# A change to a kernel

A Trainium2 kernel in Tile for eight cores. Each change is traced through the code before it is run; then its result is given, and at the end why.

## The inputs

From the reference program:

~~~python
kernel_name = 'mk_conv_seq_d2_conv_nchw512_r4_beae93'
~~~

The reference program's inputs, by name, type and shape, before any split over the cores:

~~~text
x: bfloat16 [16, 128, 32, 32]
L0_conv_norm_w: bfloat16 [128]
L0_conv_norm_b: bfloat16 [128]
L0_conv_qkv_w: bfloat16 [384, 128]
L0_conv_qkv_b: bfloat16 [384]
L0_conv_proj_w: bfloat16 [128, 128]
L0_conv_proj_b: bfloat16 [128]
L1_conv_norm1_w: bfloat16 [1, 128, 1, 1]
L1_conv_conv_w: bfloat16 [128, 128]
L1_conv_conv_b: bfloat16 [128]
L1_conv_norm2_w: bfloat16 [1, 128, 1, 1]
L1_conv_ffn_w1: bfloat16 [512, 128]
L1_conv_ffn_b1: bfloat16 [512]
L1_conv_ffn_w2: bfloat16 [128, 512]
L1_conv_ffn_b2: bfloat16 [128]
~~~

## The kernel

This version passes the check below.

~~~python
import concourse.bass as bass
import concourse.tile as tile
from concourse import mybir
from concourse.libnrt import (
    PhysicalAddress,
    get_dma_mask_from_physical,
    logical_to_physical_core_id,
)
F32 = mybir.dt.float32
BF16 = mybir.dt.bfloat16
I32 = mybir.dt.int32
ACTF = mybir.ActivationFunctionType
ALU = mybir.AluOpType
ET = mybir.EngineType
C = 128
L = 1024
NIMG = 2
BLOCKS = [(0, 0, 512), (0, 512, 512), (1, 0, 256), (1, 512, 512), (1, 256, 256)]
NB = len(BLOCKS)
NMID = 3
MCOLS = [sum(w for _, _, w in BLOCKS[:b]) for b in range(NMID + 1)]
PIECES = [[(c, 256) for c in range(0, w, 256)] for _, _, w in BLOCKS]
LAG = 2
UG = 3
TAIL = (
    "3A 0E 4U 4V 4N 0e 4O 4n 3B 3b 4L 1E 0F 0S 3C 4l 1e 0G 0T 4R 2E 1F 3D 1S 4r 4A 1G 3E 4B 1T 4b 2F 2S 3e 4C 3F 4D 3S 3G 3T 4E 4F 4S"
)
WARM = (8, 1, 2)
MID_WARM = (3, 4)
WARM_COLS = {False: 768, True: 256}
SAFE = 82944.0
def input_shard_spec():
    return {"x": (("core_a", "core_b", "hbm"), None, None, None)}
def kernel(tc, ins, outs):
    nc = tc.nc
    ins = {k: v[tuple(slice(None) for _ in v.shape)] for k, v in ins.items()}
    out = outs[0][:, :, :, :]
    out_v = out.rearrange("(r i) c h w -> i c r (h w)", i=NIMG)
    x_v = ins["x"].rearrange("i c h w -> i c (h w)")
    from contextlib import ExitStack
    with ExitStack() as es:
        cst = es.enter_context(tc.tile_pool(name="cst", bufs=1))
        stg = es.enter_context(tc.tile_pool(name="stg", bufs=1))
        ppool = es.enter_context(tc.tile_pool(name="pp", bufs=6))
        wk = es.enter_context(tc.tile_pool(name="wk", bufs=2))
        wl = es.enter_context(tc.tile_pool(name="wl", bufs=1))
        fb = es.enter_context(tc.tile_pool(name="fb", bufs=2))
        ps_m = es.enter_context(
            tc.tile_pool(name="ps_m", bufs=2, space=bass.MemoryType.PSUM)
        )
        s_scope = es.enter_context(ExitStack())
        ps_s = [
            s_scope.enter_context(
                tc.tile_pool(name=f"ps_s{a}", bufs=1, space=bass.MemoryType.PSUM)
            )
            for a in range(2)
        ]
        tail = {}
        turn = {"s": 0, "e": 0}
        def in_turn(kind, pools):
            turn[kind] += 1
            return pools[(turn[kind] - 1) % len(pools)]
        def misc(shape=(C, 512), dt=F32):
            if tail:
                tail["n"] += 1
                if tail["n"] % 3 == 0:
                    return tail["t"].tile(list(shape), dt, name="misc", tag="t")
            return ps_m.tile(list(shape), dt, name="misc", tag="m")
        def stile():
            return in_turn("s", ps_s).tile([C, UG * 512], F32, name="sps", tag="s")
        parts = [(b, k) for b in range(NB) for k in range(len(PIECES[b]))]
        sem_of = {p: a for a, p in enumerate(parts)}
        recv = {(b, k): stg.tile([C, 8, PIECES[b][k][1]], BF16, name=f"recv{b}{k}") for b, k in parts}
        ysb = {(b, k): stg.tile([C, PIECES[b][k][1]], BF16, name=f"ysb{b}{k}") for b, k in parts}
        cc = es.enter_context(
            tc.collective(
                replica_groups=[list(range(8))],
                shared_outs=[r[:] for r in recv.values()],
                sems=len(parts),
            )
        )
        ms = tc.manual_schedule(engines={ET.PE, ET.Activation, ET.DVE, ET.Pool})
        es.enter_context(ms)
        xs = [cst.tile([C, L], BF16, name=f"x{i}") for i in range(NIMG)]
        nc.sync.dma_start(out=xs[0][:, 0:512], in_=x_v[0, :, 0:512])
        nc.scalar.dma_start(out=xs[0][:, 512:1024], in_=x_v[0, :, 512:1024])
        qw_nat = cst.tile([C, 3, C], BF16, name="qw_nat")
        nc.sync.dma_start(
            out=qw_nat[:], in_=ins["L0_conv_qkv_w"].rearrange("(t p) c -> p t c", p=C)
        )
        NV = 11
        vecs = cst.tile([NV, C], BF16, name="vecs")
        vec_srcs = [
            ins["L0_conv_norm_w"],
            ins["L0_conv_norm_b"],
            ins["L0_conv_proj_b"],
            ins["L1_conv_conv_b"],
            ins["L1_conv_ffn_b2"],
            ins["L1_conv_norm1_w"].rearrange("a c h w -> (a c h w)"),
            ins["L1_conv_norm2_w"].rearrange("a c h w -> (a c h w)"),
        ]
        qb_row = cst.tile([1, 3 * C], BF16, name="qb_row")
        nc.scalar.dma_start(out=vecs[0:1, :], in_=vec_srcs[0][None, :])
        nc.sync.dma_start(out=vecs[1:2, :], in_=vec_srcs[1][None, :])
        nc.scalar.dma_start(out=qb_row[:], in_=ins["L0_conv_qkv_b"][None, :])
        nc.scalar.preload_act_table_set("exp_and_others")
        nc.sync.dma_start(out=xs[1][:], in_=x_v[1])
        for i in range(2, 7):
            nc.sync.dma_start(out=vecs[i : i + 1, :], in_=vec_srcs[i][None, :])
        nc.sync.dma_start(
            out=vecs[7:11, :], in_=ins["L1_conv_ffn_b1"].rearrange("(t c) -> t c", c=C)
        )
        pw_nat = cst.tile([C, C], BF16, name="pw_nat")
        nc.sync.dma_start(out=pw_nat[:], in_=ins["L0_conv_proj_w"])
        cw_nat = cst.tile([C, C], BF16, name="cw_nat")
        nc.sync.dma_start(out=cw_nat[:], in_=ins["L1_conv_conv_w"])
        w1_nat = cst.tile([C, 4, C], BF16, name="w1_nat")
        nc.sync.dma_start(
            out=w1_nat[:], in_=ins["L1_conv_ffn_w1"].rearrange("(t p) c -> p t c", p=C)
        )
        w2_nat = cst.tile([C, 4 * C], BF16, name="w2_nat")
        nc.sync.dma_start(out=w2_nat[:], in_=ins["L1_conv_ffn_w2"])
        ident = cst.tile([C, C], BF16, name="ident")
        identf = cst.tile([C, C], F32, name="identf")
        nc.gpsimd.memset(identf[:], 0.0)
        nc.gpsimd.affine_select(
            out=identf[:], in_=identf[:], compare_op=ALU.not_equal, fill=1.0, base=0,
            pattern=[[-1, C]], channel_multiplier=1,
        )
        neg_half = cst.tile([C, 8], F32, name="neg_half")
        nc.gpsimd.memset(neg_half[:], -0.5)
        vT = [[cst.tile([C, 4, 8, 32], BF16, name=f"vT{i}{h}") for h in range(2)] for i in range(NIMG)]
        pw_pad = cst.tile([C, 8, 32], BF16, name="pw_pad")
        mneg = cst.tile([C, 4, 4, 32], BF16, name="mneg")
        for h in range(2):
            nc.gpsimd.memset(vT[0][h][:, :, :, 16:32], 1.0)
        nc.gpsimd.memset(mneg[:], 0.0)
        nc.gpsimd.memset(pw_pad[:], 0.0)
        ones_b = cst.tile([C, C], BF16, name="ones_b")
        nc.vector.memset(ones_b[:], 1.0)
        junk = cst.tile([C, 512], BF16, name="junk")
        nc.vector.memset(junk[:], 0.0)
        mean_col = cst.tile([C, 1], BF16, name="mean_col")
        nc.vector.memset(mean_col[:], 1.0 / C)
        wqT = cst.tile([C, 8, 32], BF16, name="wqT")
        wkT = cst.tile([C, 8, 32], BF16, name="wkT")
        wvT = cst.tile([C, 8, 16], BF16, name="wvT")
        nc.vector.memset(wqT[:], 0.0)
        nc.vector.memset(wkT[:], 0.0)
        brow = cst.tile([1, 3, 8, 32], BF16, name="brow")
        nc.vector.memset(brow[:], 0.0)
        nc.vector.memset(brow[:, 1, :, 16:17], 1.0)
        nc.vector.tensor_copy(ident[:], identf[:])
        gsum = cst.tile([C, 32], F32, name="gsum")
        nc.vector.tensor_reduce(
            out=gsum[:], in_=identf[:].rearrange("p (g k) -> p g k", k=4),
            axis=mybir.AxisListType.X, op=ALU.add,
        )
        gmat = cst.tile([C, 32, 4], F32, name="gmat")
        nc.vector.tensor_scalar(
            out=gmat[:], in0=gsum[:, :, None].to_broadcast([C, 32, 4]),
            scalar1=0.25, scalar2=None, op0=ALU.mult,
        )
        hid = [[cst.tile([C, 512], BF16, name=f"hid{i}{h}") for h in range(2)] for i in range(NIMG)]
        qT = [
            [[cst.tile([C, 512], BF16, name=f"q{i}{g}{h}") for h in range(2)] for g in range(2)]
            for i in range(NIMG)
        ]
        kT = [
            [[cst.tile([C, 512], BF16, name=f"k{i}{g}{h}") for h in range(2)] for g in range(2)]
            for i in range(NIMG)
        ]
        vcol = cst.tile([C, NV], F32, name="vcol")
        bcol = cst.tile([C, 6], F32, name="bcol")
        bvb = cst.tile([C, 2], BF16, name="bvb")
        pbias = cst.tile([C, 1], F32, name="pbias")
        pwT = cst.tile([C, 2, C], BF16, name="pwT")
        cwT = cst.tile([C, C], BF16, name="cwT")
        w1T = cst.tile([C, 4 * C], BF16, name="w1T")
        w2T = cst.tile([C, 4, C], BF16, name="w2T")
        dsel = cst.tile([C, 4], BF16, name="dsel")
        hsel = cst.tile([C, 4], BF16, name="hsel")
        hselh = cst.tile([C, 4], F32, name="hselh")
        NW, NBB, PB, CB, B2, N1W, N2W, B1 = range(8)
        gnt = {}
        def gn_stats(i, h):
            if h == 0:
                gnt[i] = cst.tile([C, 2, 6], F32, name=f"bnst{i}")
            nc.vector.bn_stats(
                out=gnt[i][:, h, :], in_=xs[i][:, 512 * h : 512 * h + 512]
            )
        def gn_mm(i):
            st = gnt[i]
            mv = wk.tile([C, 2], F32, name="mv", tag="mv")
            nc.vector.bn_aggr(out=mv[:], in_=st[:].rearrange("p a b -> p (a b)"))
            nc.vector.scalar_tensor_tensor(
                out=mv[:, 1:2], in0=mv[:, 0:1], scalar=mv[:, 0:1], in1=mv[:, 1:2],
                op0=ALU.mult, op1=ALU.add,
            )
            gnt[i] = mv
        def gn_mm2(i):
            st2 = gnt[i]
            gps = misc((C, 2))
            nc.tensor.matmul(
                gps[:], lhsT=gmat[:].rearrange("p g k -> p (g k)"), rhs=st2[:],
                start=True, stop=True,
            )
            gm = wk.tile([C, 5], F32, name="gm", tag="gm")
            nc.vector.tensor_copy(gm[:, 0:1], gps[:, 0:1])
            nc.vector.tensor_scalar(
                out=gm[:, 2:3], in0=gps[:, 0:1], scalar1=-1.0, scalar2=None, op0=ALU.mult
            )
            nc.vector.tensor_scalar(
                out=gm[:, 1:2], in0=gps[:, 1:2], scalar1=1e-5, scalar2=None, op0=ALU.add
            )
            nc.vector.scalar_tensor_tensor(
                out=gm[:, 3:4], in0=gm[:, 0:1], scalar=gm[:, 2:3], in1=gm[:, 1:2],
                op0=ALU.mult, op1=ALU.add,
            )
            rs = wk.tile([C, 3], F32, name="rs", tag="rs")
            nc.gpsimd.tensor_tensor(
                out=rs[:, 0:1], in0=gm[:, 3:4], in1=neg_half[:, 0:1], op=ALU.pow
            )
            gnt[i] = (gm, rs)
        def gn_mw(i):
            gm, rs = gnt[i]
            nc.vector.tensor_tensor(
                out=gm[:, 4:5], in0=gm[:, 0:1], in1=vcol[:, NW : NW + 1], op=ALU.mult
            )
        def gn_scale(i):
            gm, rs = gnt[i]
            nc.vector.tensor_tensor(
                out=rs[:, 1:2], in0=rs[:, 0:1], in1=vcol[:, NW : NW + 1], op=ALU.mult
            )
            nc.vector.scalar_tensor_tensor(
                out=rs[:, 2:3], in0=rs[:, 0:1], scalar=gm[:, 4:5],
                in1=vcol[:, NBB : NBB + 1], op0=ALU.mult, op1=ALU.subtract,
            )
            for h in range(2):
                nc.vector.tensor_scalar(
                    out=hid[i][h][:],
                    in0=xs[i][:, 512 * h : 512 * h + 512],
                    scalar1=rs[:, 1:2], scalar2=rs[:, 2:3],
                    op0=ALU.mult, op1=ALU.subtract,
                )
                if (i, h) == (0, 0):
                    nc.vector.tensor_copy(bcol[:], sa[:, 128:134])
        def qk_mm(dst_ps, i, s, g, h):
            w = (wqT, wkT)[s]
            nc.tensor.matmul(
                dst_ps,
                lhsT=w[:, 4 * g : 4 * g + 4, :].rearrange("c h k -> c (h k)"),
                rhs=hid[i][h][:], start=True, stop=True,
            )
        def qk_evac(src_ps, i, s, g, h, act=False, cols=slice(0, 512)):
            dst = (qT, kT)[s][i][g][h][:, cols]
            src_ps = src_ps[:, cols]
            bias = bcol[:, 2 * s + g : 2 * s + g + 1]
            if act:
                nc.scalar.activation(out=dst, in_=src_ps, func=ACTF.Identity, bias=bias)
            else:
                nc.vector.tensor_scalar(
                    out=dst, in0=src_ps, scalar1=bias, scalar2=None, op0=ALU.add,
                )
        def warm_up(sp, cols):
            nc.tensor.matmul(
                sp[:, 0:cols], lhsT=ones_b[:], rhs=junk[:, 0:cols],
                start=True, stop=True,
            )
        wt = stile()
        for r in range(WARM[0]):
            warm_up(wt, 512)
        gn_stats(0, 0)
        gn_stats(0, 1)
        gn_mm(0)
        gn_mm2(0)
        warm_up(wt, 512)
        st = stile()
        tp = st[:, 0:192].bitcast(BF16)
        sa = st[:, 512:1024]
        vps = st[:, 1024:1040].bitcast(BF16)
        nc.tensor.transpose(vps[:, 0:2], vecs[0:2, :], ident[0:2, 0:2])
        for t in range(3):
            nc.tensor.transpose(tp[:, C * t : C * t + C], qw_nat[:, t, :], ident[:])
        tpv = tp.rearrange("c (h k) -> c h k", k=48)
        nc.vector.tensor_copy(vcol[:, 0:2], vps[:, 0:2])
        nc.vector.tensor_copy(wqT[:, :, 0:16], tpv[:, :, 0:16])
        gn_mw(0)
        nc.vector.tensor_copy(wkT[:, :, 0:16], tpv[:, :, 16:32])
        qbv = qb_row[:].rearrange("p (h s k) -> p s h k", s=3, k=16)
        nc.scalar.activation(out=brow[:, :, :, 0:16], in_=qbv, func=ACTF.Copy)
        for s in range(3):
            for g in range(2):
                nc.tensor.matmul(
                    sa[:, 128 + 2 * s + g : 128 + 2 * s + g + 1],
                    lhsT=brow[:, s, 4 * g : 4 * g + 4, :].rearrange("p h k -> p (h k)"),
                    rhs=ones_b[0:1, 0:1],
                    start=True, stop=True,
                )
        for r in range(WARM[1]):
            warm_up(wt, 512)
        gn_scale(0)
        sb = misc()
        sc = misc()
        for c, dst in ((0, sb[:, 0:256]), (256, st[:, 1280:1536])):
            nc.tensor.matmul(
                dst, lhsT=wqT[:, 0:4, :].rearrange("c h k -> c (h k)"),
                rhs=hid[0][0][:, c : c + 256], start=True, stop=True,
            )
        qk_mm(sc[:], 0, 1, 0, 0)
        for r in range(WARM[2]):
            warm_up(wt, 512)
        qk_evac(st[:, 1024:1536], 0, 0, 0, 0, act=True, cols=slice(256, 512))
        qk_evac(sb, 0, 0, 0, 0, cols=slice(0, 256))
        qk_evac(sc, 0, 1, 0, 0, act=True, cols=slice(0, 128))
        nc.vector.tensor_copy(wvT[:], tpv[:, :, 32:48])
        nc.vector.tensor_reduce(
            out=hselh[:], in_=identf[:].rearrange("p (j k) -> p j k", k=32),
            axis=mybir.AxisListType.X, op=ALU.add,
        )
        nc.vector.tensor_copy(hsel[:], hselh[:])
        nc.vector.tensor_copy(
            dsel[:], identf[:].rearrange("p (j k) -> p j k", k=32)[:, :, 16]
        )
        qk_evac(sc, 0, 1, 0, 0, cols=slice(128, 512))
        def f_qk(i, s, g, h):
            ps = misc()
            qk_mm(ps[:], i, s, g, h)
            qk_evac(ps, i, s, g, h)
        def f_v(i, half):
            ps = misc()
            for t in range(4):
                nc.tensor.matmul(
                    ps[:, 128 * t : 128 * t + 128],
                    lhsT=hid[i][half][:, 128 * t : 128 * t + 128],
                    rhs=wvT[:].rearrange("c h k -> c (h k)"),
                    start=True, stop=True,
                )
            nc.vector.tensor_copy(
                vT[i][half][:, :, :, 0:16],
                ps[:].rearrange("p (s h k) -> p s h k", s=4, h=8),
            )
        flag = [cst.tile([1, 1], I32, name=f"flag{i}") for i in range(3)]
        sqt = {}
        def f_square(i, s, g, h):
            src = (qT, kT)[s][i][g][h]
            t = wk.tile([C, 512], BF16, name="sq", tag=f"sq{s}{g}{h}", bufs=1)
            nc.vector.tensor_tensor(out=t[:], in0=src[:], in1=src[:], op=ALU.mult)
            sqt[(i, s, g, h)] = t
        kmax = [cst.tile([1, 1], F32, name=f"kmax{i}") for i in range(NIMG)]
        def f_norm(i, halves, keys):
            q = [(i, 0, g, h) for g in range(2) for h in halves]
            k = [(i, 1, g, h) for g in range(2) for h in range(2)] if keys else []
            mc = wk.tile([C, 2], BF16, name="mc", tag="mc")
            for tiles in [q + k] if len(q + k) < 7 else [q, k]:
                ps = misc((C, 16 * len(tiles)))
                for a, tl in enumerate(tiles):
                    for t in range(4):
                        nc.tensor.matmul(
                            ps[:, 16 * a + 4 * t : 16 * a + 4 * t + 4],
                            lhsT=sqt[tl][:, 128 * t : 128 * t + 128],
                            rhs=hsel[:], start=True, stop=True,
                        )
                for c, part in enumerate((q, k)):
                    if part and part[0] in tiles:
                        a = 16 * tiles.index(part[0])
                        nc.vector.tensor_reduce(
                            out=mc[:, c : c + 1], in_=ps[:, a : a + 16 * len(part)],
                            axis=mybir.AxisListType.X, op=ALU.max,
                        )
                if tiles is not k and len(q + k) > 6:
                    yield 1
            yield mc
        def f_flag2(fl, i, mc, keys):
            n = 1 + keys
            ps = misc((1, n, C))
            for s in range(n):
                nc.tensor.matmul(
                    ps[:, s, :], lhsT=mc[:, s : s + 1], rhs=ident[:],
                    start=True, stop=True,
                )
            m2 = wk.tile([1, 2], F32, name="m2", tag="m2")
            nc.vector.tensor_reduce(
                out=m2[:, 0:n], in_=ps[:], axis=mybir.AxisListType.X, op=ALU.max,
            )
            if keys:
                nc.vector.tensor_copy(kmax[i][:], m2[:, 1:2])
            nc.vector.tensor_scalar(
                out=fl[:], in0=m2[:, 0:1], scalar1=kmax[i][:], scalar2=SAFE,
                op0=ALU.mult, op1=ALU.is_le,
            )
        def gen_pro0():
            f_v(0, 0)
            yield 0
            f_qk(0, 1, 0, 1)
            yield 1
            f_qk(0, 0, 1, 0)
            f_square(0, 0, 0, 0)
            f_square(0, 1, 0, 0)
            yield 1
            f_qk(0, 1, 1, 0)
            f_square(0, 1, 0, 1)
            f_square(0, 0, 1, 0)
            yield 1
            f_qk(0, 1, 1, 1)
            f_square(0, 1, 1, 0)
            yield 1
            f_v(0, 1)
            f_square(0, 1, 1, 1)
            yield 1
            (mc,) = f_norm(0, [0], True)
            yield 1
            f_flag2(flag[0], 0, mc, True)
            yield 1
            f_qk(0, 0, 0, 1)
            yield 1
            f_qk(0, 0, 1, 1)
            f_square(0, 0, 0, 1)
            yield 1
            f_square(0, 0, 1, 1)
            yield 2
            (mc,) = f_norm(0, [1], False)
            yield 1
            f_flag2(flag[2], 0, mc, False)
        def gen_w():
            vp = misc((C, 16), BF16)
            nc.tensor.transpose(vp[:, 0:NV], vecs[0:NV, :], ident[0:NV, 0:NV])
            nc.vector.tensor_copy(vcol[:, 2:NV], vp[:, 2:NV])
            nc.vector.tensor_copy(
                pw_pad[:, :, 0:16], pw_nat[:].rearrange("o (h k) -> o h k", k=16)
            )
            yield 1
            pp = misc((C, 2, C), BF16)
            for g in range(2):
                nc.tensor.transpose(
                    pp[:, g, :],
                    pw_pad[:, 4 * g : 4 * g + 4, :].rearrange("o h k -> o (h k)"),
                    ident[:],
                )
            nc.vector.tensor_copy(pwT[:], pp[:])
            nc.vector.tensor_copy(bvb[:], bcol[:, 4:6])
            yield 2
            pb = misc((C, 1))
            for g in range(2):
                nc.tensor.matmul(
                    pb[:], lhsT=pwT[:, g, :], rhs=bvb[:, g : g + 1],
                    start=(g == 0), stop=(g == 1),
                )
            nc.vector.tensor_tensor(
                out=pbias[:], in0=pb[:], in1=vcol[:, PB : PB + 1], op=ALU.add
            )
            yield 1
            cp = misc((C, C), BF16)
            nc.tensor.transpose(cp[:], cw_nat[:], ident[:])
            nc.vector.tensor_copy(cwT[:], cp[:])
            yield 1
            wp = misc((C, 4, C), BF16)
            for t in range(4):
                nc.tensor.transpose(wp[:, t, :], w1_nat[:, t, :], ident[:])
            nc.vector.tensor_scalar(
                out=w1T[:], in0=wp[:].rearrange("c t h -> c (t h)"),
                scalar1=vcol[:, N2W : N2W + 1], scalar2=None, op0=ALU.mult,
            )
            yield 1
            wp2 = misc((C, 4, C), BF16)
            for t in range(4):
                nc.tensor.transpose(wp2[:, t, :], w2_nat[:, C * t : C * t + C], ident[:])
            nc.vector.tensor_copy(w2T[:], wp2[:])
        def gen_img1():
            for h in range(2):
                nc.gpsimd.memset(vT[1][h][:, :, :, 16:32], 1.0)
            gn_stats(1, 0)
            gn_stats(1, 1)
            yield 1
            gn_mm(1)
            yield 1
            gn_mm2(1)
            yield 2
            gn_mw(1)
            gn_scale(1)
            yield 2
            for g in range(2):
                for s in range(2):
                    for h in range(2):
                        f_qk(1, s, g, h)
                        yield 1
                        f_square(1, s, g, h)
                f_v(1, g)
                yield 1
            yield 1
            for mc in f_norm(1, [0, 1], True):
                yield 1
            f_flag2(flag[1], 1, mc, True)
        def put_max(i, parts, sp):
            for g, hf in parts:
                mxs = fb.tile([C, 4, 4, 2], F32, name="mxs", tag="mxs")
                for j in range(4):
                    rows = slice(32 * j, 32 * j + 32)
                    for tt in range(4):
                        for h in range(2):
                            nc.tensor.matmul(
                                sp[:], lhsT=qT[i][g][hf][rows, 128 * tt : 128 * tt + 128],
                                rhs=kT[i][g][h][rows, :], start=True, stop=True,
                            )
                            nc.vector.tensor_reduce(
                                out=mxs[:, tt, j, h : h + 1], in_=sp[:],
                                axis=mybir.AxisListType.X, op=ALU.max,
                            )
                nc.vector.tensor_reduce(
                    out=mneg[:, :, :, 16], in_=mxs[:], axis=mybir.AxisListType.X,
                    op=ALU.max,
                )
                nc.vector.tensor_scalar(
                    out=mneg[:, :, :, 16], in0=mneg[:, :, :, 16], scalar1=-1.0,
                    scalar2=None, op0=ALU.mult,
                )
                for tt in range(4):
                    nc.tensor.matmul(
                        sp[:, 128 * tt : 128 * tt + 128],
                        lhsT=mneg[:, tt].rearrange("p h k -> p (h k)"),
                        rhs=ident[:], start=True, stop=True,
                    )
                qs = qT[i][g][hf][:]
                nc.vector.tensor_tensor(out=qs, in0=sp[:], in1=qs, op=ALU.add)
        def unless_safe(fl, engines):
            safe = nc.values_load(
                fl[:], engines=engines, min_val=0, max_val=1,
                skip_runtime_bounds_check_because="result of a comparison",
            )
            return tc.If(safe == 0, preferred_fallthrough_block=False)
        an_t = {}
        def gen_norm(b, g, pv):
            w = BLOCKS[b][2]
            nt = w // C
            pvs = wk.tile([C, 512], BF16, name="pvs", tag="pvs")
            nc.vector.tensor_copy(pvs[:, 0:w], pv[:, 0:w])
            yield -1
            dps = misc((C, 4, 4))
            for t in range(nt):
                nc.tensor.matmul(
                    dps[:, t, :], lhsT=pvs[:, C * t : C * t + C], rhs=dsel[:],
                    start=True, stop=True,
                )
            rt = wk.tile([C, 4, 4], F32, name="rt", tag="rt")
            nc.vector.reciprocal(rt[:, 0:nt], dps[:, 0:nt])
            rx = wk.tile([C, 4, 4, 32], BF16, name="rx", tag="rx")
            nc.gpsimd.tensor_copy(
                rx[:, 0:nt], rt[:, 0:nt, :, None].to_broadcast([C, nt, 4, 32])
            )
            yield 1
            rb = misc()
            for t in range(nt):
                nc.tensor.matmul(
                    rb[:, C * t : C * t + C],
                    lhsT=rx[:, t].rearrange("p j k -> p (j k)"),
                    rhs=ident[:], start=True, stop=True,
                )
            an = wk.tile([C, 512], BF16, name=f"an{g}", tag=f"an{g}", bufs=4)
            nc.vector.tensor_tensor(
                out=an[:, 0:w], in0=pvs[:, 0:w], in1=rb[:, 0:w], op=ALU.mult
            )
            an_t[(b, g)] = an
            if g == 1:
                yield 1
        def rms(b, src, nm, wcol=None):
            w = BLOCKS[b][2]
            nt = w // C
            sq = wk.tile([C, 512], BF16, name="rsq", tag="rsq")
            yield "cut"
            nc.vector.tensor_tensor(out=sq[:, 0:w], in0=src[:], in1=src[:], op=ALU.mult)
            yield -2
            mp = misc((C, 4))
            for t in range(nt):
                nc.tensor.matmul(
                    mp[:, t : t + 1], lhsT=sq[:, C * t : C * t + C], rhs=mean_col[:],
                    start=True, stop=True,
                )
            me = wk.tile([C, 4], F32, name="me", tag="me")
            nc.vector.tensor_scalar(
                out=me[:, 0:nt], in0=mp[:, 0:nt], scalar1=1e-8, scalar2=None, op0=ALU.add
            )
            rr = wk.tile([C, 4], BF16, name="rr", tag="rr")
            nc.gpsimd.tensor_tensor(
                out=rr[:, 0:nt], in0=me[:, 0:nt], in1=neg_half[:, 0:nt], op=ALU.pow
            )
            yield 1
            rb = misc()
            for t in range(nt):
                nc.tensor.matmul(
                    rb[:, C * t : C * t + C],
                    lhsT=rr[:, t : t + 1].to_broadcast([C, C]),
                    rhs=ident[:], start=True, stop=True,
                )
            if nm == "a" and b < NMID:
                xn = mid_x[:, MCOLS[b] : MCOLS[b] + w]
            else:
                xn = wl.tile([C, w], BF16, name=f"xn{nm}{b}")
            if wcol is None:
                nc.vector.tensor_tensor(out=xn[:], in0=src[:], in1=rb[:, 0:w], op=ALU.mult)
            else:
                nc.vector.scalar_tensor_tensor(
                    out=xn[:], in0=src[:], scalar=wcol, in1=rb[:, 0:w],
                    op0=ALU.mult, op1=ALU.mult,
                )
            rms_out[(b, nm)] = xn
        rms_out = {}
        mid_x = wl.tile([C, MCOLS[NMID]], BF16, name="mid_x")
        mid_h = wl.tile([C, MCOLS[NMID]], BF16, name="mid_h")
        def gen_l1(b):
            i, t0, w = BLOCKS[b]
            pp = misc()
            for g in range(2):
                nc.tensor.matmul(
                    pp[:, 0:w], lhsT=pwT[:, g, :], rhs=an_t[(b, g)][:, 0:w],
                    start=(g == 0), stop=(g == 1),
                )
            x1 = wl.tile([C, w], F32, name=f"x1{b}")
            nc.vector.scalar_tensor_tensor(
                out=x1[:], in0=pp[:, 0:w], scalar=pbias[:], in1=xs[i][:, t0 : t0 + w],
                op0=ALU.add, op1=ALU.add,
            )
            yield from rms(b, x1, "a", vcol[:, N1W : N1W + 1])
            yield "gate"
            if b < NMID:
                h1 = mid_h[:, MCOLS[b] : MCOLS[b] + w]
                if b == 0:
                    nc.scalar.activation(out=mid_h[:], in_=mid_x[:], func=ACTF.Gelu)
            else:
                h1 = wl.tile([C, w], BF16, name=f"h1{b}")
                nc.scalar.activation(
                    out=h1[:], in_=rms_out[(b, "a")][:], func=ACTF.Gelu
                )
            yield 1
            cp = misc()
            if b < 2:
                for _ in range(MID_WARM[b]):
                    warm_up(cp, 512)
            nc.tensor.matmul(cp[:, 0:w], lhsT=cwT[:], rhs=h1[:], start=True, stop=True)
            x2 = wl.tile([C, w], F32, name=f"x2{b}")
            nc.vector.scalar_tensor_tensor(
                out=x2[:], in0=cp[:, 0:w], scalar=vcol[:, CB : CB + 1], in1=x1[:],
                op0=ALU.add, op1=ALU.add,
            )
            yield from rms(b, x2, "b")
            yield "gate"
            xn2 = rms_out[(b, "b")]
            h2 = wl.tile([C, 4, w], BF16, name=f"h2{b}")
            per = 1024 // w
            for t0_ in range(0, 4, per):
                fp = in_turn("e", tail["e"]).tile([C, 1024], F32, name="fp", tag="e")
                for t in range(per):
                    nc.tensor.matmul(
                        fp[:, w * t : w * t + w],
                        lhsT=w1T[:, C * (t0_ + t) : C * (t0_ + t) + C],
                        rhs=xn2[:], start=True, stop=True,
                    )
                for t in range(per):
                    nc.scalar.activation(
                        out=h2[:, t0_ + t, :], in_=fp[:, w * t : w * t + w],
                        func=ACTF.Gelu, bias=vcol[:, B1 + t0_ + t : B1 + t0_ + t + 1],
                    )
                if t0_ + per < 4:
                    yield "cut"
            yield 2
            for k, (c0, cw) in enumerate(PIECES[b]):
                yp = misc()
                for t in range(4):
                    nc.tensor.matmul(
                        yp[:, 0:cw], lhsT=w2T[:, t, :], rhs=h2[:, t, c0 : c0 + cw],
                        start=(t == 0), stop=(t == 3),
                    )
                nc.vector.scalar_tensor_tensor(
                    out=ysb[b, k][:], in0=yp[:, 0:cw], scalar=vcol[:, B2 : B2 + 1],
                    in1=x2[:, c0 : c0 + cw], op0=ALU.add, op1=ALU.add,
                )
                yield 0
                send(b, k)
                if k + 1 < len(PIECES[b]):
                    yield 0
        def send(b, k):
            i, t0, _ = BLOCKS[b]
            c0, cw = PIECES[b][k]
            cols = slice(t0 + c0, t0 + c0 + cw)
            mine, got, sem = ysb[b, k], recv[b, k], cc.sems[sem_of[b, k]]
            for arm in tc.SwitchCoreId([ET.Pool, ET.SP]):
                rank = arm.logical % 8
                base = arm.logical - rank
                phys = [
                    logical_to_physical_core_id(base + r, arm.node_id_4)
                    for r in range(8)
                ]
                me = arm.pa.phys
                if rank == 0:
                    cc.wait_entry_barrier(synchronizes=[got[:]])
                    nc.sync.dma_start(out=out_v[i, :, 0, cols], in_=mine[:])
                    total = sum(
                        get_dma_mask_from_physical(phys[r], me).bit_count()
                        for r in range(1, 8)
                    )
                    cc.wait_inc(sem, total, acquire=[got[:]])
                    nc.sync.dma_start(out=out_v[i, :, 1:8, cols], in_=got[:, 1:8, :])
                else:
                    pa = PhysicalAddress.from_phys(phys[0], node_id=arm.node_id_4)
                    cc.remote_dma(
                        got[:, rank, :], mine[:],
                        remote_sem=sem, pid=pa.pnc, routing_id=pa.rid,
                        dma_engine_mask=get_dma_mask_from_physical(me, phys[0]),
                    )
        units = [
            (b, g, sg, j)
            for b in range(NB) for g in range(2)
            for sg in range(8 * BLOCKS[b][2] // 512) for j in range(4)
        ]
        cuts = list(range(0, 32, UG)) + list(range(32, len(units) + UG, UG))
        groups = [units[a:z] for a, z in zip(cuts[:-1], cuts[1:])]
        NS = len(groups)
        ptiles = {}
        pvt = {}
        last_step = {}
        for n, grp in enumerate(groups):
            for u in grp:
                last_step[u[0]] = n
        def s_unit(dst, unit):
            b, g, sg, j = unit
            i, t0, w = BLOCKS[b]
            for k in range(512 // w):
                st = sg * (512 // w) + k
                nc.tensor.matmul(
                    dst[:, w * k : w * k + w],
                    lhsT=kT[i][g][st // 4][
                        32 * j : 32 * j + 32, 128 * (st % 4) : 128 * (st % 4) + 128
                    ],
                    rhs=qT[i][g][t0 // 512][32 * j : 32 * j + 32, t0 % 512 : t0 % 512 + w],
                    start=True, stop=True,
                )
        def exp_act(dst, src):
            nc.scalar.activation(out=dst, in_=src, func=ACTF.Exp, scale=0.25)
        def emit_s(n, warm=0):
            sp = stile()
            for c in range(0, warm, 512):
                warm_up(sp[:, c:], min(512, warm - c))
            for u, unit in enumerate(groups[n]):
                s_unit(sp[:, 512 * u : 512 * u + 512], unit)
            pt = ppool.tile([C, UG * 512], BF16, name="pt", tag="pt")
            w = 512 * len(groups[n])
            exp_act(pt[:, 0:w], sp[:, 0:w])
            return pt
        def redo_s(n, pt, sp):
            for u, unit in enumerate(groups[n]):
                s_unit(sp, unit)
                exp_act(pt[:, 512 * u : 512 * u + 512], sp[:])
        def emit_pv(n, pt):
            for u, (b, g, sg, j) in enumerate(groups[n]):
                i, t0, w = BLOCKS[b]
                if (b, g) not in pvt:
                    pvt[(b, g)] = misc()
                pv = pvt[(b, g)]
                for k in range(512 // w):
                    st = sg * (512 // w) + k
                    nc.tensor.matmul(
                        pv[32 * j : 32 * j + 32, 0:w],
                        lhsT=vT[i][st // 4][:, st % 4, 4 * g + j, :],
                        rhs=pt[:, 512 * u + w * k : 512 * u + w * k + w],
                        start=(st == 0), stop=(st == 7),
                        skip_group_check=True,
                    )
                    if (st, j) == (7, 3):
                        post.append((b, g, pv))
        post = []
        fill = {}
        gated = {}
        def add(name, gen, n, prio):
            fill[name] = [gen, n, prio, False]
        def run(name, n):
            f = fill[name]
            r = next(f[0], "end")
            if r == "cut" and not tail:
                r = next(f[0], "end")
            if r == "end":
                del fill[name]
            elif r == "gate":
                gated[name] = fill.pop(name)
            else:
                f[1] = n + (0 if r == "cut" else abs(r))
                f[3] = r != "cut" and r < 0
            return r
        def open_gate(name, n):
            f = gated.pop(name)
            f[1] = n
            f[2] = name - 9
            fill[name] = f
        def chain(b, g, pv):
            yield from gen_norm(b, g, pv)
            if g == 1:
                yield from gen_l1(b)
        def do_post(n):
            while post:
                b, g, pv = post.pop(0)
                name = b if g == 1 else (b, 0)
                add(name, chain(b, g, pv), n, -1 if b < NMID else 8)
                run(name, n)
                if g == 1:
                    fill[name][2] = 5 + b if b < 2 else -2
        def fillers(n, k):
            big, none = False, True
            for _ in range(k):
                ready = [(f[2], f[1], nm) for nm, f in fill.items() if f[1] <= n]
                if not ready:
                    break
                nm = min(ready, key=lambda r: r[0:2])[2]
                big = big or nm in ("pro0", "i1") or isinstance(nm, int)
                run(nm, n)
                none = False
            return none, big
        def light(n):
            ready = [(f[2], f[1], nm) for nm, f in fill.items() if f[1] <= n and f[3]]
            if ready and not opens(n) and n not in IFS:
                return min(ready, key=lambda r: r[0:2])[2]
        def opens(n):
            return any(u[0:2] not in pvt for u in groups[n - LAG])
        IF0 = 8
        IFS = (IF0, 16, 42, 47)
        QUIET = (IF0, 15, 16, 41, 46, 47)
        G1 = 42
        MID = 67
        add("pro0", gen_pro0(), 0, -2)
        heavy = False
        idle = True
        for n in range(NS):
            lt = light(n) if n > IF0 and idle else None
            heavy = max(heavy, lt is not None)
            ptiles[n] = emit_s(
                n, warm=0 if n in (0, G1 + 1, G1 + 6) else WARM_COLS[heavy]
            )
            heavy = False
            if lt is not None:
                run(lt, n)
            if n >= LAG:
                emit_pv(n - LAG, ptiles.pop(n - LAG))
            if n == IF0:
                with unless_safe(flag[0], [ET.PE, ET.DVE, ET.Activation]):
                    sp = misc()
                    put_max(0, [(0, 0), (1, 0)], sp)
                    for r in range(n + 1):
                        if r in ptiles:
                            redo_s(r, ptiles[r], sp)
                        else:
                            pt = fb.tile([C, UG * 512], BF16, name="rpt", tag="rpt")
                            redo_s(r, pt, sp)
                            emit_pv(r, pt)
            if n == 16:
                with unless_safe(flag[2], [ET.PE, ET.DVE]):
                    put_max(0, [(0, 1), (1, 1)], misc())
            if n == G1:
                assert "i1" not in fill, "i1"
                with unless_safe(flag[1], [ET.PE, ET.DVE]):
                    put_max(1, [(0, 0), (0, 1)], misc())
            if n == G1 + 5:
                with unless_safe(flag[1], [ET.PE, ET.DVE]):
                    put_max(1, [(1, 0), (1, 1)], misc())
            idle, nb = True, len(post)
            do_post(n)
            if not nb and n not in QUIET and (n < G1 or n + 1 == NS or not opens(n + 1)):
                idle, heavy = fillers(n, 2 if n in (0, NS - 1) else 1)
            if n == 9:
                add("w", gen_w(), n, 0)
            if n == 10:
                add("i1", gen_img1(), n, -0.5)
            if n == MID:
                assert sorted(gated) == list(range(NMID)), (gated, fill)
                for nm in range(NMID):
                    open_gate(nm, n)
                    run(nm, n)
                    fill[nm][1] = NS
            if n == MID + 2:
                for nm in (0, 1):
                    run(nm, n)
                    fill[nm][1] = n + 1 + 2 * nm
                fill[2][1] = n + 1
        s_scope.close()
        tail["e"] = [
            es.enter_context(
                tc.tile_pool(name=f"ps_e{a}", bufs=1, space=bass.MemoryType.PSUM)
            )
            for a in range(2)
        ]
        tail["t"] = es.enter_context(
            tc.tile_pool(name="ps_t", bufs=1, space=bass.MemoryType.PSUM)
        )
        tail["n"] = 0
        wt = tail["t"].tile([C, 512], F32, name="wt", tag="w")
        assert not fill, fill
        for tok in TAIL.split():
            if tok[0] == "W":
                for _ in range(int(tok[1:])):
                    warm_up(wt, 512)
                continue
            b = int(tok[0])
            if tok[1] in "UV":
                n = NS - 2 if tok[1] == "U" else NS - 1
                emit_pv(n, ptiles.pop(n))
                continue
            if tok[1] == "N":
                do_post(NS)
                continue
            if b in gated:
                open_gate(b, NS)
            run(b, NS)
        assert not fill and not gated, (list(fill), list(gated))
~~~

## The check

Each version is built for the chip and then run in the instruction-level simulator with its race detector on. The run must end, and the outputs must be finite and agree with the reference within bounds. A version can fail by a data race, a semaphore race, a deadlock, NaN or inf, wrong values, a read of memory that it has not written, or a refusal by the build. The simulator fills memory that was never written with NaN and refuses most reads of bytes that still belong to an earlier tile. Tile gives a tile its slot at its first write; tiles of one tag take their slots in the order in which the code first writes them, while other ready work may be reordered; a deadlock over slots is found when the kernel is built.

## Change 1, to the kernel above

~~~diff
--- before.py
+++ after.py
@@ -532,7 +532,7 @@
         def gen_norm(b, g, pv):
             w = BLOCKS[b][2]
             nt = w // C
-            pvs = wk.tile([C, 512], BF16, name="pvs", tag="pvs")
+            pvs = wk.tile([C, 512], BF16, name="pvs", tag="pvs", bufs=3)
             nc.vector.tensor_copy(pvs[:, 0:w], pv[:, 0:w])
             yield -1
             dps = misc((C, 4, 4))
@@ -774,8 +774,10 @@
         def run(name, n):
             f = fill[name]
             r = next(f[0], "end")
+            print('LOG', n, name, r)
             if r == "cut" and not tail:
                 r = next(f[0], "end")
+            print('LOG', n, name, r)
             if r == "end":
                 del fill[name]
             elif r == "gate":
@@ -818,7 +820,7 @@
                 return min(ready, key=lambda r: r[0:2])[2]
         def opens(n):
             return any(u[0:2] not in pvt for u in groups[n - LAG])
-        IF0 = 8
+        IF0 = 9
         IFS = (IF0, 16, 42, 47)
         QUIET = (IF0, 15, 16, 41, 46, 47)
         G1 = 42
@@ -861,7 +863,7 @@
             idle, nb = True, len(post)
             do_post(n)
             if not nb and n not in QUIET and (n < G1 or n + 1 == NS or not opens(n + 1)):
-                idle, heavy = fillers(n, 2 if n in (0, NS - 1) else 1)
+                idle, heavy = fillers(n, 2 if n == NS - 1 else 1)
             if n == 9:
                 add("w", gen_w(), n, 0)
             if n == 10:
~~~

### Trace

1. Hunks in order. (a) Tag `pvs` in `wk` gets `bufs=3`: one more 1 KiB slot per partition. (b) Two `print` calls in `run`; they touch no tile. (c) `IF0` 8→9 moves the first `If` and alters `IFS`, `QUIET` and the `n > IF0` test. (d) `fillers` gets 1 trip at n=0 instead of 2.

2. `pvs`: one producer, read within its own chain; a third slot only loosens reuse. The rough SBUF sum is about 180 KiB against about 208 KiB usable (the Trainium skill's page on SBUF), so 1 KiB fits. The prints read only `n`, `name`, `r`, all bound.

3. Is flag[0] ready for the `If` at n=9? `pro0` now runs: n=0 `f_v(0,0)`, n=1 K half 1, n=2, 3, 4 the g=1 tiles, n=5 `f_v(0,1)`, n=6 norm, n=7 `f_flag2`, n=8 `f_qk(0,0,0,1)`. The flag precedes the `If`. `kT[0][0][1]` is first read by a score matmul in unit 16 in group 5, written at n=1; `vT[0][1]` is first read by emit_pv(5) at n=7, written at n=5. Both are in order.

4. Inside the `If` at n=9: `ptiles` holds 8 and 9, so r=0..7 take `rpt` and `emit_pv`. Those are units 0..23, all (0,0), whose pv tile exists; unit 31 is not included, so `post` stays empty. `sp = misc()` takes the second `ps_m` slot. Sound.

5. The filler schedule contains assertions, so it is followed by hand. Units total 256 and NS=86; the (b,g) posts fall at n = 12, 23, 34, 44, 50, 55, 66, ... and `opens(n)` is true at 13, 23, 34, 45, 50, 55, 66, ...

6. Passing code: pro0 at 9 and 10, i1 step 1 at 11, post at 12, pro0 at 13 and 14 (end), i1 steps 2, 3, 4 at 17, 19, 21, w1 at 20, w2 at 22, i1 steps 5-14 at 24-33, 15 at 35, 16-18 at 37-39, w3 at 40.
Changed code: n=9 quiet, pro0 at 10 and 11 (`yield 2`, next 13), then 13 and 14 (end). flag[2] is still ready for 16. i1 step 1 at 17, 2 at 19, 3 at 20 (next 22), w1 at 21, i1 step 4 at 22, step 5 at 24, end at 39. `assert "i1" not in fill` holds at 42. w2 lands at 40, one step behind.

7. From 43, passing code: w4 at 43, w5 at 45, w6 at 48 (light runs chain 1 step 2 there). Chain 0 step 3 at 51, step 4 at 53 (`-2`, next 55), step 5 at 56 beside light chain 2 step 2. Chain 2 steps 3, 4 at 57, 58, chain 0 gate at 59, chain 2 step 5 at 60 and gate at 61, chain 1 step 3 at 62, step 4 at 63 (next 65), light step 5 at 65, gate by the filler at 67. The assertion at MID=67 then holds with no spare trip, which agrees with the passing version.

8. Changed code: w3 at 43, post of b=1 at 44, w4 at 45, 46 and 47 quiet, w5 at 48 with light chain 1 step 2, 49 skipped by `opens(50)`, post at 50. At 51 light runs (2,0), and the filler picks w6 (priority 0) over chain 0 (priority 5). (2,0) ends at 52, chain 0 step 3 at 53, 54 skipped by `opens(55)`, post of b=2 at 55.
At 56 light runs chain 2 step 2 and the filler runs chain 0 step 4 (next 58). Chain 2 (priority -2) takes 57 and 58; chain 0 step 5 is at 59, chain 2 step 5 at 60 and gate at 61, chain 0 gate at 62, chain 1 step 3 at 63, step 4 at 64 (`yield -2`, next 66).

9. Can chain 1 still reach its gate by 67? At 65 fillers are skipped by `opens(66)`. At 66 `light` is barred by `opens`, and the post of (3,0) bars fillers. At 67 `light` picks chain 1 (priority 6 before 8): step 5, `yield 1`, f[1]=68. The filler at 67 sees only (3,0) ready. Chain 1 stays in `fill`, one run short of "gate".

10. Then `if n == MID: assert sorted(gated) == list(range(NMID))` compares [0, 2] with [0, 1, 2] and raises while the kernel is being constructed. Nothing in it depends on data or on Tile's reordering.

11. Weighing: the moved `If`, the flags, the tile order and the space all hold. The lost trip at n=0 delays w by one, then chain 0 and chain 1, past a limit that had no slack. Forecast: the kernel's own assertion stops the build at n=67, before any simulation.

Verdict before the run: the build refuses it (chance of passing: 4 in 100).

### Result

The version passed the check.

## Why change 1 passed

A near version deadlocked:

~~~text
concourse.bass_interp.DeadlockException: Deadlock detected!
Tile pvs_1861 (needed by I-1862, InstTensorCopy from kernel.py::536) is waiting for a slot of tag 'pvs' (without tag= or offset=, a tile's tag is its name) of pool 'wk' (bufs=2); all of that tag's slots are held by pvs_1079, pvs_1586.
If the tiles on a line above must be live at the same time, raise bufs= for their tag or give some of them another tag.
Core 0, ins I-1874, InstMatmult from kernel.py::540 deadlocked waiting for instruction I-1862, InstTensorCopy from kernel.py::536 to complete in instruction I-1874
[cut]
~~~

From that version to this one:

~~~diff
--- before.py
+++ after.py
@@ -533,5 +533,5 @@
             w = BLOCKS[b][2]
             nt = w // C
-            pvs = wk.tile([C, 512], BF16, name="pvs", tag="pvs")
+            pvs = wk.tile([C, 512], BF16, name="pvs", tag="pvs", bufs=3)
             nc.vector.tensor_copy(pvs[:, 0:w], pv[:, 0:w])
             yield -1
~~~

The deciding place is the lifetime of `pvs`. `gen_norm` writes it in its first segment. The `dps` matmuls read it in the second and the `an` multiply reads it in the third, so a chain parked at priority `5 + b` keeps its slot.

The changed schedule has chain 0 parked from n=23, chain 1 from n=44, and (2,0) writing at n=50, while chain 0's third segment is written only at n=51 and chain 1's at n=62. That makes three live tiles.

The message fits. `pvs_1861` waits while `pvs_1079` and `pvs_1586` hold both slots (chains 0 and 1, the only earlier ones still unreleased in the count), and I-1874, a matmul from the `dps` line, waits for copy I-1862. The ids 1863 to 1873 between them match a `sps` tile, a warm matmul, six width-256 S matmuls, a `pt` tile, one exp and the `dps` tile. That points to (2,0) read by `light` at n=51.

Chain 0's releasing multiply needs its `rb` matmul, which is written later on PE, so the wait closes into a cycle. `bufs=3` lets the copy proceed. (2,0) then ends before (2,1) writes, so a fourth slot is not needed.

The rule, from the message and the stated slot behaviour, is that slots must cover the next tile and all tiles whose release needs an instruction written behind that tile's first write or its consumer on the same in-order engine. The original kernel passes with two slots. Its extra filler at n=0 lets w3 run at 40, w4 at 42, w5 at 43 and w6 at 45, so the filler at 48 is free for chain 0's third segment, and that slot is released before (2,0) writes at n=50.

On a chip. No chip run of this version is shown, and a pass in the simulator leaves that open.

The trace in hindsight. The first slip is in steps 7 and 8: both skip the filler at n=42. `QUIET` holds 41, 46 and 47 but not 42, and `opens(43)` is false, so a filler runs there. In the changed code it runs w3 at 42, w4 at 43, w5 at 45 and w6 at 48. Chain 0's third segment is then at 51 and its gate at 59, chain 2's gate is at 61, and chain 1's segments 3, 4 and 5 are at 62, 63 and 65. At 67 `light` takes (3,0) and the filler takes chain 1 to its gate, so `assert sorted(gated) == list(range(NMID))` holds. Steps 9, 10 and 11 inherit the slip, as does step 7's claim that the passing version has no spare trip. The count was treated as certain.

A warning was on the page. Steps 7 and 8 put chain 0's third segment at 51 and at 53, both after (2,0) takes `pvs` at 50. With `bufs=2`, that order predicts the slot cycle even for the original kernel, which passes. The count therefore disagreed with the passing code and should not have carried a 4 percent forecast.

Step 2 was also too thin. "a third slot only loosens reuse" is true, but it never asked how many chains hold `pvs` at once. The late schedule was followed for the assertion and never for slot lifetimes, where the edit acts. The flag, `kT`, `vT` and `If` checks in steps 3 and 4 stand.

To carry over. When a change shifts a hand-ordered filler schedule, count the live tiles of each rotating tag at every post. If the same hand count would break the passing version, distrust the count before forecasting from it.
